# Chunked gated cross-attention followed by an integer-scaled gated feed-forward block

A Trainium2 kernel in raw Bass, and a series of changes to it. Each change is traced through the code, then its result is given.

The kernel walks over the batch rows in a software pipeline: each `step` call handles one row `f` at its front (norm, transposes, gates), one row `m` in its middle (chunk scores, decay, states) and one row `b` at its back (head norm, residual, second norm). PE does transposes and matmuls into the eight PSUM banks named `T0` to `ST`, ACT and DVE evacuate them, Pool does the `pow`, broadcast and all-reduce work, and the sync engine moves rows between HBM and the arena. All SBUF buffers are views of one arena, and many are doubled by row parity. Every cross-engine order is an explicit semaphore: a producer's `then_inc` and a consumer's wait for a count, in the row steps mostly built from `r.b`, while `Chain.link` gives DVE a wait on its own earlier instruction. After the rows, the feed-forward loops run projections in three hi/lo passes, scale the results and add the stored rows.

## The inputs

The reference program's inputs, by name, type and shape:

~~~text
x: float32 [8, 512, 256]
ctx_1024: float32 [8, 512, 256]
L0_xattn_w_igate: float32 [4, 768]
L0_xattn_b_igate: float32 [4]
L0_xattn_w_fgate: float32 [4, 768]
L0_xattn_b_fgate: float32 [4]
L0_xattn_ln_weight: float32 [256]
L0_ffn_w_gate: float32 [768, 256]
L0_ffn_w_up: float32 [768, 256]
L0_ffn_w_down: float32 [256, 768]
~~~

## The kernel

This version passes the check below. Parts that the changes do not touch are left out, as marked.

~~~python
import concourse.bass as bass
from concourse import mybir
from contextlib import ExitStack
def attention_ffn(nc, x, ctx_1024, w_igate, b_igate, w_fgate, b_fgate, ln_weight,
                  w_gate, w_up, w_down, out):
    F32, F16 = mybir.dt.float32, mybir.dt.float16
    I16, U16, I32 = mybir.dt.int16, mybir.dt.uint16, mybir.dt.int32
    ALU, ACT, AX = mybir.AluOpType, mybir.ActivationFunctionType, mybir.AxisListType.X
    RMAX = bass.bass_isa.ReduceOp.max
    ds = bass.ds
    P = 128
    B, S, H = x.shape
    NH = w_igate.shape[0]
    DH = H // NH
    NC = S // P
    KH = H // P
    HP = NH // KH
    FF = w_gate.shape[0]
    FT = FF // P
    BW = FT * S
    VA = DH + 1
    QMAX = 32767.0
    WBLOCK, WQMAX = 32, 7.0
    LN_EPS, NORM_EPS, MIN_SCALE = 1e-5, 1e-6, 1e-12
    NEGATIVE_TOP = 0.279
    W_AT = {1: 0, 2: NH, 3: 3 * NH}
    E_AT = 6 * NH
    N_AT = 9 * NH
    ARGS = 13 * NH
    h_dram = nc.dram_tensor("h_rows", [B, S, H], F32, kind="Internal").ap()
    with ExitStack() as stack:
        def sem(name):
            return stack.enter_context(nc.semaphore(name))
        ARENA = 53200
        arena = stack.enter_context(nc.sbuf_tensor("arena", [P, ARENA], F32))
# ... lines 36 to 52 left out
            def __init__(self, at, end):
                self.at, self.end = at, end
            def take(self, *dims, dt=F32):
                n = 1
                for d in dims:
                    n *= d
                v = view(self.at, *dims, dt=dt)
                self.at += (n if dt in (F32, I32) else n // 2)
                self.at += self.at % 2
                assert self.at <= self.end, (self.at, self.end)
                return v
        HALF = BW // 2
        GU_AT, GQ_AT = 0, B * BW
        XS_AT = GQ_AT + B * HALF
        KEEP_AT = XS_AT + KH * B * S
# ... lines 68 to 84 left out
        TW = BW // 3
        SIG_AT = keep.at
# ... lines 87 to 97 left out
        ctx = [at.take(NC, NH, VA) for _ in range(2)]
        q_nat = at.take(NC, H)
        qT = [at.take(KH, S) for _ in range(2)]
        kT = [at.take(KH, S) for _ in range(2)]
        gsb = at.take(NC, 2 * NH)
        nabs = at.take(NC, NH)
        e_f = at.take(NC, NH)
        l_f = at.take(NC, NH)
        logf = at.take(NC, NH)
        f_sb = at.take(NC, NH)
        a_pad = [at.take(NC, NH, P // NH) for _ in range(2)]
        m_row = at.take(S)
        g_row = at.take(S)
        m_bc = [at.take(NH, S) for _ in range(2)]
        args = at.take(ARGS)
        wexp = [at.take(ARGS) for _ in range(2)]
        dec = [at.take(NH, P) for _ in range(NC)]
        prob = [at.take(NH, P) for _ in range(2)]
        kw = at.take(3, NH, DH)
        state = at.take(KH, HP, VA)
        inter = at.take(NH, VA)
        num = [at.take(NC, NH, VA) for _ in range(2)]
        nstat = [at.take(NC, NH, 6) for _ in range(2)]
        cen = at.take(NC, H)
        x2 = cen
# ... lines 123 to 126 left out
        mhalf = at.take(NC * NH)
        ident = at.take(P)
        tri = at.take(P)
        ones = at.take(P)
# ... lines 131 to 134 left out
        w8T = misc.take(3 * KH, 2 * NH)
        wgq = misc.take(KH, 2 * NH)
        wgkv = misc.take(KH, 2 * NH)
        bias8 = misc.take(NC, 2 * NH)
        lnw = misc.take(H)
        ident16 = misc.take(P, dt=F16)
        WN = 2 * FT * H + KH * FF
        WB = WN // WBLOCK
# ... lines 143 to 151 left out
        pw2 = keep.take(4)
        amp = keep.take(4)
        psum = stack.enter_context(nc.psum_tensor("psum", [P, 8, 512], F32))
        T0, T1, G, SE, SO, OB, IB, ST = range(8)
        psum16 = psum[:, SE:SE + 2, :].bitcast(F16)
        wflat = [w.rearrange("p a b c -> p (a b c)") for w in (wgT, wuT, wdT)]
        w_parts = [wflat[n // 3][:, (n % 3) * 1024:(n % 3 + 1) * 1024] for n in range(9)]
        def col(n):
            return sc[:, n:n + 1]
        names = ("const_ready gates_in bias_in w_in lnw_in "
                 "w_max_ready w_max_all w_split w_tr w_tr_out "
                 "gw_tr gw_sb gw_ready "
                 "ln1_var ln1_rstd ln1_nm ln1_out ktr k_out qtr q_out gates_ps gates_row gates_tr gates_sb "
                 "nabs_ready logf_e logf_l logf_ready fsum_ps f_out a_ready a_tr m_scan m_bcast "
                 "m_masked m_nat args_ready wexp_ready "
                 "scores dec_ready prob_ready intra kw_ready state_ps state_sb inter_ps num_ready "
                 "norm_var norm_rstd norm_ready heads_out scaled_ready h_ready ln2_var ln2_rstd ln2_nm ln2_out "
                 "x2tr x2_out x2_max "
                 "xmax_row xmax_all x16_ready xhi_ready xs_ready mm_gate gate_out gate_max "
                 "gmax_row gmax_all gate_scale top_q top_sig top_ready flag_ready "
                 "all_q all_sig all_sq all_p all_max pmax_row pmax_all p_scale "
                 "gq_ready sig_ready sq_ready p_ready mm_up up_out up_max umax_row umax_all up_scale "
                 "uq_ready o_ready o_max omax_row omax_all o_scale o_int o_hi o_split mm_down down_out "
                 "lnw_ready ctx_ready held "
                 "chain_w chain_a chain_b chain_c chain_f "
# ... lines 177 to 180 left out
        START = {"x2tr": 2, "x2_max": 1, "heads_out": 1, "x2_out": 2}
        h_back = [sem(f"h_back{p}") for p in range(2)]
        y_stored = [sem(f"y_stored{p}") for p in range(2)]
        def wait(eng, sm, value):
            if isinstance(value, int) and value <= 0:
                return
            if isinstance(sm, str):
                eng.wait_ge(s[sm], value + START.get(sm, 0))
            else:
                eng.wait_ge(sm, value)
        def hold(eng):
            eng.sem_inc(s["held"], 1)
        def row_of(t, r, c):
            return t[:, ds(r.b, 1), c, :].rearrange("p o h -> p (o h)")
        class Chain:
            def __init__(self, eng, name, base=0):
                self.eng, self.name, self.base, self.n = eng, name, base, 0
            def link(self, ins):
                self.n += 1
                ins.then_inc(s[self.name], 1)
                self.eng.wait_ge(s[self.name], self.base + self.n)
        class Row:
            def __init__(self, half, par):
                self.b, self.half, self.par = 2 * half + par, half, par
        def steps(eng, step):
            step(Row(0, 0), None, None)
            step(Row(0, 1), Row(0, 0), None)
            with eng.Fori(0, B // 2 - 1) as i:
                step(Row(i + 1, 0), Row(i, 1), Row(i, 0))
                step(Row(i + 1, 1), Row(i + 1, 0), Row(i, 1))
            step(None, Row(B // 2 - 1, 1), Row(B // 2 - 1, 0))
            step(None, None, Row(B // 2 - 1, 1))
        block = stack.enter_context(nc.Block())
        @block.sync
        def _(sp):
            for name, n in START.items():
                sp.sem_inc(s[name], n)
            def load_x(first, n, done):
                sp.dma_start(xh[:, first:first + n].rearrange("p b c h -> p (b c) h"),
                             x[first:first + n].rearrange("b (c p) h -> p (b c) h", p=P)).then_inc(done, 16)
            def load_ctx(r):
                sp.dma_start(c_nat[r.par], ctx_1024[ds(r.b, 1)].rearrange("o (c p) h -> p (o c) h", p=P))\
                    .then_inc(ctx_in[r.par], 16)
# ... lines 224 to 233 left out
            def reload(r, half):
                wait(sp, "kw_ready", 3 * (r.b + 1))
                hold(sp)
                wait(sp, "ktr", 2 * (r.b + 1))
                hold(sp)
                wait(sp, "ctx_ready", r.b + 1)
                hold(sp)
                load_ctx(Row(half, r.par))
            def store_h(r):
                wait(sp, "h_ready", r.b + 1)
                hold(sp)
                sp.dma_start(h_dram[ds(r.b, 1)].rearrange("o (c p) h -> p (o c) h", p=P),
                             xh[:, ds(r.b, 1)].rearrange("p o c h -> p (o c) h")).then_inc(s["h_stored"], 16)
# ... lines 247 to 258 left out
            def fetch(b, p):
                sp.dma_start(h_back_buf[p], h_dram[ds(b, 1)].rearrange("o (c p) h -> p (o c) h", p=P))\
                    .then_inc(h_back[p], 16)
            def store_y(b, p):
                sp.wait_ge(s["down_out"], 2 * (b + 1) + 4)
                hold(sp)
                sp.dma_start(out[ds(b, 1)].rearrange("o (c p) h -> p (o c) h", p=P), y_buf[p])\
                    .then_inc(y_stored[p], 16)
# ... lines 267 to 280 left out
        def _(pool):
# ... lines 282 to 308 left out
            def front(r):
                pool.wait_ge(s["ln1_var"], r.b + 1)
                wait(pool, "ln1_out", r.b)
                hold(pool)
                pool.tensor_tensor(out=rs1, in0=v1, in1=mhalf[:, 0:NC], op=ALU.pow)\
                    .then_inc(s["ln1_rstd"], 1)
            def front_max(r):
                pool.wait_ge(s["m_scan"], r.b + 1)
                wait(pool, "dec_ready", NC * (r.b - 1))
                hold(pool)
                for h in range(NH):
                    last = pool.partition_broadcast(m_bc[r.par][:, h, :],
                                                    m_row[h * (P // NH):h * (P // NH) + 1, :])
                last.then_inc(s["m_bcast"], 1)
                pool.wait_ge(s["m_bcast"], r.b + 1)
                hold(pool)
                v = m_bc[r.par].rearrange("p h (c t) -> p (h c) t", t=P)
                pool.affine_select(out=v, in_=v, compare_op=ALU.is_ge, fill=1e30, base=0,
                                   pattern=[[0, NH * NC], [1, P]], channel_multiplier=-1)\
                    .then_inc(s["m_masked"], 1)
            def back_norm(r):
                pool.wait_ge(s["norm_var"], r.b + 1)
                hold(pool)
                pool.tensor_tensor(out=t6.rearrange("p a b -> p (a b)"),
                                   in0=t5.rearrange("p a b -> p (a b)"), in1=mhalf, op=ALU.pow)\
                    .then_inc(s["norm_rstd"], 1)
                pool.wait_ge(s["lnw_ready"], 1)
                pool.wait_ge(s["heads_out"], r.b + 1 + START["heads_out"])
                hold(pool)
                pool.tensor_tensor(out=cen, in0=cen, in1=lnw.unsqueeze(1).to_broadcast([P, NC, H]),
                                   op=ALU.mult).then_inc(s["scaled_ready"], 1)
            def back_rstd(r):
                pool.wait_ge(s["ln2_var"], r.b + 1)
                hold(pool)
                pool.tensor_tensor(out=rs2, in0=v2, in1=mhalf[:, 0:NC], op=ALU.pow)\
                    .then_inc(s["ln2_rstd"], 1)
            pool.wait_ge(s["lnw_in"], 16)
            pool.tensor_scalar(lnw, lnw, 1.0, None, ALU.add).then_inc(s["lnw_ready"], 1)
            def step(f, m, b):
                if f:
                    front(f)
                if b:
                    back_norm(b)
                if b:
                    back_rstd(b)
                    pool.wait_ge(s["ln2_rstd"], b.b + 1)
                    hold(pool)
                if f:
                    front_max(f)
                if f and not m:
                    pool.wait_ge(s["m_masked"], 1)
                    pool.wait_ge(s["w_max_ready"], 1)
                    pool.partition_all_reduce(pw2[:, 0:3], tmx[:, 0:3], P, RMAX).then_inc(s["w_max_all"], 1)
                    pool.wait_ge(s["w_max_all"], 1)
            steps(pool, step)
            def reduce_all(col, src, n, row, done, v=1):
                pool.wait_ge(s[row], v)
                pool.partition_all_reduce(sc[:, col:col + n], sc[:, src:src + n], P, RMAX)\
                    .then_inc(s[done], 1)
# ... lines 368 to 375 left out
        def _(act):
            act.preload_act_table_set("natural_log_exp_and_others")
            def weights_out():
                for n in range(9):
                    act.wait_ge(s["w_tr"], n + 1)
                    nc.scalar.activation(w_parts[n], psum16[:, n % 2, :], ACT.Copy)\
                        .then_inc(s["w_tr_out"], 1)
            def front_ln(r):
                act.wait_ge(s["ln1_nm"], r.b + 1)
                wait(act, "qtr", 2 * r.b)
                hold(act)
                for c in range(NC):
                    last = nc.scalar.activation(q_nat[:, c, :], row_of(xh, r, c), ACT.Identity,
                                                scale=rs1[:, c:c + 1], bias=nm1[:, c:c + 1])
                last.then_inc(s["ln1_out"], 1)
            def front_q(r):
                wait(act, "inter_ps", 3 * (r.b - 1))
                wait(act, "scores", NC * (r.b - 1))
                for k in range(KH):
                    act.wait_ge(s["qtr"], 2 * r.b + k + 1)
                    nc.scalar.activation(qT[r.par][:, k, :], psum[:, T0 + k, :], ACT.Copy)\
                        .then_inc(s["q_out"], 1)
            def front_ctx(r):
                act.wait_ge(ctx_in[r.par], 16 * (r.half + 1))
                wait(act, "intra", NC * (r.b - 1))
                nc.scalar.activation(ctx[r.par].rearrange("p c h v -> p (c h) v")[:, :, 0:DH],
                                     c_nat[r.par].rearrange("p c (h d) -> p (c h) d", d=DH), ACT.Copy)\
                    .then_inc(s["ctx_ready"], 1)
            def front_grow(r):
                act.wait_ge(s["gates_ps"], r.b + 1)
                wait(act, "gates_tr", r.b)
                nc.scalar.activation(g_row[0:2 * NH, :], psum[0:2 * NH, G, :], ACT.Copy)\
                    .then_inc(s["gates_row"], 1)
            def front_logf(r):
                act.wait_ge(s["nabs_ready"], r.b + 1)
                nc.scalar.activation(e_f, nabs, ACT.Exp).then_inc(s["logf_e"], 1)
                act.wait_ge(s["logf_e"], r.b + 1)
                wait(act, "logf_ready", r.b)
                nc.scalar.activation(l_f, e_f, ACT.Ln, bias=1.0).then_inc(s["logf_l"], 1)
            def front_exp(r):
                act.wait_ge(s["args_ready"], r.b + 1)
                wait(act, "num_ready", NC * (r.b - 1))
                wait(act, "kw_ready", 3 * (r.b - 1))
                wait(act, "norm_var", r.b - 1)
                nc.scalar.activation(wexp[r.par], args, ACT.Exp).then_inc(s["wexp_ready"], 1)
            def decay(r, c):
                if c == 0:
                    act.wait_ge(s["m_masked"], r.b + 1)
                wait(act, "prob_ready", 2 * (NC * (r.b - 1) + c + 1))
                for h in range(NH):
                    last = nc.scalar.activation(dec[c][:, h, :], m_bc[r.par][:, h, c * P:(c + 1) * P],
                                                ACT.Exp, scale=-1.0, bias=a_pad[r.par][:, c, h, 0:1])
                last.then_inc(s["dec_ready"], 1)
            def state_out(r, i):
                act.wait_ge(s["state_ps"], 3 * r.b + i)
                wait(act, "inter_ps", 3 * r.b + i - 1)
                for j in range(HP):
                    rows = slice(j * DH, (j + 1) * DH)
                    v = psum[rows, ST, 0:KH * HP * VA].rearrange("p (k j v) -> p k j v", k=KH, j=HP)
                    last = nc.scalar.activation(state[rows, :, j, :], v[:, :, j, :], ACT.Copy,
                                                scale=DH ** -0.5)
                last.then_inc(s["state_sb"], 1)
            def back_heads(r):
                act.wait_ge(s["norm_ready"], r.b + 1)
                wait(act, "x2tr", 2 * r.b)
                wait(act, "x2_max", r.b)
                for c in range(NC):
                    for h in range(NH):
                        last = nc.scalar.activation(cen[:, c, h * DH:(h + 1) * DH], num[r.par][:, c, h, 0:DH],
                                                    ACT.Identity, scale=gg[:, c, h:h + 1],
                                                    bias=gm[:, c, h:h + 1])
                last.then_inc(s["heads_out"], 1)
            def back_ln(r):
                act.wait_ge(s["ln2_nm"], r.b + 1)
                hold(act)
                for c in range(NC):
                    last = nc.scalar.activation(x2[:, c, :], row_of(xh, r, c), ACT.Identity,
                                                scale=rs2[:, c:c + 1], bias=nm2[:, c:c + 1])
                last.then_inc(s["ln2_out"], 1)
            def back_x2(r):
                for k in range(KH):
                    wait(act, "x2tr", 2 * r.b + k + 1)
                    hold(act)
                    nc.scalar.activation(x2T[:, k, ds(r.b * S, S)], psum[:, T0 + k, :], ACT.Copy)\
                        .then_inc(s["x2_out"], 1)
            def step(f, m, b):
                if m:
                    decay(m, 0)
                    decay(m, 1)
                if f:
                    front_ln(f)
                if m:
                    decay(m, 2)
                    state_out(m, 1)
                if f:
                    front_q(f)
                    front_ctx(f)
                    front_grow(f)
                if b:
                    back_heads(b)
                if m:
                    decay(m, 3)
                    state_out(m, 2)
                if f:
                    front_logf(f)
                if m:
                    state_out(m, 3)
                if b:
                    back_ln(b)
                    back_x2(b)
# ... lines 486 to 490 left out
            def evacuate(tb, t, mm, done):
                act.wait_ge(s[mm], 3 * tb + t + 1)
                hold(act)
                nc.scalar.activation(gu[:, tb, t * TW:(t + 1) * TW],
                                     psum[:, 2 * t:2 * t + 2, :].rearrange("p a b -> p (a b)"),
                                     ACT.Copy).then_inc(s[done], 1)
            with act.Fori(0, B) as tb:
                for t in range(3):
# ... lines 499 to 503 left out
            with act.If(act.value_load(flag[0:1, 0:1]) > 0):
                with act.Fori(0, B) as tb:
                    for t in range(3):
                        act.wait_ge(s["all_q"], 3 * tb + t + 1)
                        hold(act)
                        nc.scalar.activation(sig[0], gq[:, tb, t * TW:(t + 1) * TW], ACT.Sigmoid,
                                             scale=col(16)).then_inc(s["all_sig"], 1)
# ... lines 511 to 536 left out
            with act.Fori(0, B // 2) as i:
                for p in range(2):
# ... lines 539 to 541 left out
                    nc.scalar.activation(o16[:, p, :], gu[:, b, :], ACT.Copy, scale=col(45))\
                        .then_inc(s["o_int"], 1)
        @block.tensor
        def _(pe):
            pe.wait_ge(s["const_ready"], 2)
            pe.wait_ge(s["gates_in"], 32)
            for k in range(3 * KH):
                last = nc.tensor.transpose(psum[:, G, k * 2 * NH:(k + 1) * 2 * NH],
                                           w8[0:2 * NH, k * P:(k + 1) * P], ident[0:2 * NH, 0:2 * NH])
            last.then_inc(s["gw_tr"], 1)
            def turn_weights():
                pe.wait_ge(s["w_split"], 1)
                n = 0
                for w in range(3):
                    nk, nt = (KH, FT) if w < 2 else (FT, KH)
                    width = H if w < 2 else FF
                    for part in (w_hi, w_lo):
                        for k in range(nk):
                            for t in range(nt):
                                if n % 8 == 0 and n >= 16:
                                    pe.wait_ge(s["w_tr_out"], n // 8 - 1)
                                at_t = w * FT * H + t * width + k * P
                                last = nc.tensor.transpose(psum16[:, (n // 8) % 2, (n % 8) * P:(n % 8 + 1) * P],
                                                           part[:, at_t:at_t + P], ident16)
                                n += 1
                                if n % 8 == 0:
                                    last.then_inc(s["w_tr"], 1)
            def front_k(r):
                pe.wait_ge(ctx_in[r.par], 16 * (r.half + 1))
                wait(pe, "q_out", 2 * r.b)
                wait(pe, "x2_out", 2 * (r.b - 2))
                for k in range(KH):
                    for c in range(NC):
                        last = nc.tensor.transpose(psum[:, T0 + k, c * P:(c + 1) * P],
                                                   c_nat[r.par][:, c, k * P:(k + 1) * P], ident)
                    last.then_inc(s["ktr"], 1)
            def front_q(r):
                pe.wait_ge(s["ln1_out"], r.b + 1)
                for k in range(KH):
                    pe.wait_ge(s["k_out"], 2 * r.b + k + 1)
                    for c in range(NC):
                        last = nc.tensor.transpose(psum[:, T0 + k, c * P:(c + 1) * P],
                                                   q_nat[:, c, k * P:(k + 1) * P], ident)
                    last.then_inc(s["qtr"], 1)
            def front_kgates(r):
                pe.wait_ge(s["gw_ready"], 1)
                pe.wait_ge(s["k_out"], 2 * (r.b + 1))
                wait(pe, "args_ready", r.b)
                for k in range(KH):
                    nc.tensor.matmul(psum[0:2 * NH, G, :], wgkv[:, k, :], kT[r.par][:, k, :],
                                     start=k == 0, stop=False)
            def front_gates(r):
                for k in range(KH):
                    pe.wait_ge(s["q_out"], 2 * r.b + k + 1)
                    last = nc.tensor.matmul(psum[0:2 * NH, G, :], wgq[:, k, :], qT[r.par][:, k, :],
                                            start=False, stop=k == KH - 1)
                last.then_inc(s["gates_ps"], 1)
            def front_gtr(r):
                pe.wait_ge(s["gates_row"], r.b + 1)
                hold(pe)
                for c in range(NC):
                    last = nc.tensor.transpose(psum[:, G, c * 2 * NH:(c + 1) * 2 * NH],
                                               g_row[0:2 * NH, c * P:(c + 1) * P], ident[0:2 * NH, 0:2 * NH])
                last.then_inc(s["gates_tr"], 1)
            def front_fsum(r):
                pe.wait_ge(s["logf_ready"], r.b + 1)
                to = psum[:, G, 0:NC * NH].rearrange("p (c h) -> p c h", h=NH)
                nc.tensor.matmul(to, tri, logf, start=True, stop=False)
                for c in range(NC - 1):
                    last = nc.tensor.matmul(to[:, c + 1:NC, :], ones,
                                            logf[:, c:c + 1, :].to_broadcast([P, NC - 1 - c, NH]),
                                            start=False, stop=c == NC - 2)
                last.then_inc(s["fsum_ps"], 1)
            def front_atr(r):
                pe.wait_ge(s["a_ready"], r.b + 1)
                for c in range(NC):
                    last = nc.tensor.transpose(psum[:, G, c * P:(c + 1) * P],
                                               a_pad[r.par][:, c, :, :].rearrange("p h z -> p (h z)"), ident)
                last.then_inc(s["a_tr"], 1)
            def front_mnat(r):
                pe.wait_ge(s["m_scan"], r.b + 1)
                for c in range(NC):
                    last = nc.tensor.matmul(psum[:, G, c * NH:(c + 1) * NH], m_row[:, c * P:(c + 1) * P],
                                            hsel, start=True, stop=True)
                last.then_inc(s["m_nat"], 1)
            def scores(r, c):
                if c == 0:
                    pe.wait_ge(s["ctx_ready"], r.b + 1)
                    pe.wait_ge(s["q_out"], 2 * (r.b + 1))
                wait(pe, "prob_ready", 2 * (NC * r.b + c))
                at_c = slice(c * P, (c + 1) * P)
                for k in range(KH):
                    for j in range(HP):
                        rows = slice(j * DH, (j + 1) * DH)
                        last = nc.tensor.matmul(psum[:, SE + j, k * P:(k + 1) * P], kT[r.par][rows, k, at_c],
                                                qT[r.par][rows, k, at_c], start=True, stop=True)
                last.then_inc(s["scores"], 1)
            def intra(r, c):
                pe.wait_ge(s["prob_ready"], 2 * (NC * r.b + c + 1))
                wait(pe, "num_ready", NC * r.b + c)
                for h in range(NH):
                    last = nc.tensor.matmul(psum[:, OB, h * VA:(h + 1) * VA], prob[c % 2][:, h, :],
                                            ctx[r.par][:, c, h, :], start=True, stop=True)
                last.then_inc(s["intra"], 1)
            def states(r, i):
                pe.wait_ge(s["kw_ready"], 3 * r.b + i)
                wait(pe, "state_sb", 3 * r.b + i - 1)
                for k in range(KH):
                    for c in range(i):
                        heads = slice(k * HP, (k + 1) * HP)
                        last = nc.tensor.matmul(psum[:, ST, k * HP * VA:(k + 1) * HP * VA],
                                                kw[:, c, heads, :].rearrange("p h d -> p (h d)"),
                                                ctx[r.par][:, c, heads, :].rearrange("p h d -> p (h d)"),
                                                start=c == 0, stop=c == i - 1)
                last.then_inc(s["state_ps"], 1)
            def inter_(r, c):
                pe.wait_ge(s["state_sb"], 3 * r.b + c)
                wait(pe, "num_ready", NC * r.b + c)
                for k in range(KH):
                    last = nc.tensor.matmul(psum[:, IB, k * HP * VA:(k + 1) * HP * VA],
                                            qT[r.par][:, k, c * P:(c + 1) * P],
                                            state[:, k, :, :].rearrange("p h d -> p (h d)"),
                                            start=True, stop=True)
                last.then_inc(s["inter_ps"], 1)
            def back_x2(r):
                pe.wait_ge(s["ln2_out"], r.b + 1)
                for k in range(KH):
                    for c in range(NC):
                        last = nc.tensor.transpose(psum[:, T0 + k, c * P:(c + 1) * P],
                                                   x2[:, c, k * P:(k + 1) * P], ident)
                    last.then_inc(s["x2tr"], 1)
            def step(f, m, b):
                if f:
                    front_k(f)
                if m:
                    scores(m, 0)
                    intra(m, 0)
                    scores(m, 1)
                    states(m, 1)
                if f:
                    front_q(f)
                    front_kgates(f)
                if m:
                    inter_(m, 1)
                    intra(m, 1)
                    scores(m, 2)
                    states(m, 2)
                if f:
                    front_gates(f)
                if m:
                    inter_(m, 2)
                    intra(m, 2)
                    scores(m, 3)
                if f:
                    front_gtr(f)
                if m:
                    states(m, 3)
                if f:
                    front_fsum(f)
                if m:
                    inter_(m, 3)
                    intra(m, 3)
                if f:
                    front_atr(f)
                if b:
                    back_x2(b)
                if f:
                    front_mnat(f)
# ... lines 710 to 712 left out
            PASSES = ((0, 0), (0, 1), (1, 0))
            def project(tb, wT, mm, out_done, before):
                for t in range(3):
                    pe.wait_ge(s[out_done], 3 * tb + t + 1 + before)
                    for m in (2 * t, 2 * t + 1):
                        n = 0
                        for wp, xp in PASSES:
                            for k in range(KH):
                                last = nc.tensor.matmul(psum[:, m, :], wT[:, wp, k, m * P:(m + 1) * P],
                                                        xs[:, xp, k, ds(tb * S, S)],
                                                        start=n == 0, stop=n == 3 * KH - 1)
                                n += 1
                    last.then_inc(s[mm], 1)
# ... lines 726 to 754 left out
        def _(dve):
            V = nc.vector
# ... lines 757 to 775 left out
            def split_weights():
# ... lines 777 to 782 left out
                for w in range(3):
                    cols = slice(w * FT * H, (w + 1) * FT * H)
                    last = V.tensor_scalar(w_hi[:, cols], w_nat[:, cols], amp[:, w:w + 1], None, ALU.mult)
                cw.link(last)
                for w in range(3):
                    cols = slice(w * FT * H, (w + 1) * FT * H)
                    last = V.scalar_tensor_tensor(w_lo[:, cols], w_nat[:, cols], amp[:, w:w + 1], w_hi[:, cols],
                                                  ALU.mult, ALU.subtract)
                last.then_inc(s["w_split"], 1)
            def front_stats(r, ch):
# ... lines 793 to 798 left out
                ch.link(last)
                wait(dve, "ln1_out", r.b)
                hold(dve)
                for c in range(NC):
                    last = V.bn_aggr(mv1[:, c, :], st1[:, c, :])
                ch.link(last)
                V.tensor_scalar(v1, mv1[:, :, 1], LN_EPS, None, ALU.add).then_inc(s["ln1_var"], 1)
            def front_nm(r):
                dve.wait_ge(s["ln1_rstd"], r.b + 1)
                V.scalar_tensor_tensor(nm1, mv1[:, :, 0], -1.0, rs1, ALU.mult, ALU.mult)\
                    .then_inc(s["ln1_nm"], 1)
            def front_k(r):
                wait(dve, "scores", NC * (r.b - 1))
                for k in range(KH):
                    dve.wait_ge(s["ktr"], 2 * r.b + k + 1)
                    V.tensor_copy(kT[r.par][:, k, :], psum[:, T0 + k, :]).then_inc(s["k_out"], 1)
            def front_gates(r):
                dve.wait_ge(s["gates_tr"], r.b + 1)
                dve.wait_ge(s["bias_in"], 16 * 2 * NC)
                V.tensor_tensor(gsb, psum[:, G, 0:NC * 2 * NH].rearrange("p (c g) -> p c g", g=2 * NH),
                                bias8, ALU.add)\
                    .then_inc(s["gates_sb"], 1)
                dve.wait_ge(s["gates_sb"], r.b + 1)
                f = gsb[:, :, NH:2 * NH]
                V.scalar_tensor_tensor(nabs, f, -1.0, f, ALU.mult, ALU.min)\
                    .then_inc(s["nabs_ready"], 1)
            def front_logf(r):
                dve.wait_ge(s["logf_l"], r.b + 1)
                V.scalar_tensor_tensor(logf, gsb[:, :, NH:2 * NH], 0.0, l_f, ALU.min, ALU.subtract)\
                    .then_inc(s["logf_ready"], 1)
            def front_a(r):
                dve.wait_ge(s["fsum_ps"], r.b + 1)
                wait(dve, "dec_ready", NC * (r.b - 1))
                fsum = psum[:, G, 0:NC * NH].rearrange("p (c h) -> p c h", h=NH)
                V.tensor_copy(f_sb, fsum)
                V.tensor_tensor(a_pad[r.par][:, :, :, 0], gsb[:, :, 0:NH], fsum, ALU.subtract)\
                    .then_inc(s["a_ready"], 1)
            def front_scan(r):
                dve.wait_ge(s["a_tr"], r.b + 1)
                wait(dve, "m_bcast", r.b)
                V.tensor_tensor_scan(m_row, psum[:, G, :], zeros[:, 0:1].to_broadcast([P, S]), -3.0e38, ALU.max, ALU.add)\
                    .then_inc(s["m_scan"], 1)
            def front_args(r, ch):
# ... lines 842 to 852 left out
                V.scalar_tensor_tensor(args[:, N_AT:ARGS].rearrange("p (c h) -> p c h", h=NH),
                                       mn, -1.0, f_sb, ALU.mult, ALU.subtract).then_inc(s["args_ready"], 1)
            def probs(r, c):
                dve.wait_ge(s["scores"], NC * r.b + c + 1)
                dve.wait_ge(s["dec_ready"], NC * r.b + c + 1)
                wait(dve, "intra", NC * r.b + c - 1)
                for j in range(HP):
                    V.scalar_tensor_tensor(prob[c % 2].rearrange("p (k j) t -> p j k t", j=HP)[:, j],
                                           psum[:, SE + j, 0:KH * P].rearrange("p (k t) -> p k t", t=P),
                                           DH ** -0.5,
                                           dec[c].rearrange("p (k j) t -> p j k t", j=HP)[:, j],
                                           ALU.mult, ALU.mult).then_inc(s["prob_ready"], 1)
            def weigh_keys(r, i):
                if i == 1:
                    dve.wait_ge(s["wexp_ready"], r.b + 1)
                    dve.wait_ge(ctx_in[r.par], 16 * (r.half + 1))
                wait(dve, "state_ps", 3 * r.b + i - 1)
                w = wexp[r.par][:, W_AT[i]:W_AT[i] + i * NH].rearrange("p (n o) -> p n o", o=1)
                V.tensor_tensor(kw.rearrange("p c h d -> p (c h) d")[:, 0:i * NH, :],
                                c_nat[r.par].rearrange("p c (h d) -> p (c h) d", d=DH)[:, 0:i * NH, :],
                                w.to_broadcast([P, i * NH, DH]), ALU.mult).then_inc(s["kw_ready"], 1)
# ... lines 874 to 905 left out
                ch.link(V.tensor_tensor(t3, rr, rr, ALU.mult))
                ch.link(V.scalar_tensor_tensor(t4, t4, 0.25, t3, ALU.mult, ALU.mult))
                V.tensor_scalar(t5, t4, LN_EPS, None, ALU.add).then_inc(s["norm_var"], 1)
            def norm_factors(r, ch):
                dve.wait_ge(s["norm_rstd"], r.b + 1)
                ch.link(V.tensor_tensor(gg, rr, t6, ALU.mult))
                V.scalar_tensor_tensor(gm, t2, -1.0, gg, ALU.mult, ALU.mult).then_inc(s["norm_ready"], 1)
            def residual(r, ch):
                dve.wait_ge(s["scaled_ready"], r.b + 1)
                row = xh[:, ds(r.b, 1)].rearrange("p o c h -> p (o c) h")
                V.tensor_tensor(row, cen, row, ALU.add).then_inc(s["h_ready"], 1)
                dve.wait_ge(s["h_ready"], r.b + 1)
                hold(dve)
                for c in range(NC):
                    last = V.bn_stats(st2[:, c, :], row_of(xh, r, c))
                ch.link(last)
                hold(dve)
                for c in range(NC):
                    last = V.bn_aggr(mv2[:, c, :], st2[:, c, :])
                ch.link(last)
                V.tensor_scalar(v2, mv2[:, :, 1], LN_EPS, None, ALU.add).then_inc(s["ln2_var"], 1)
            def back_nm(r):
                dve.wait_ge(s["ln2_rstd"], r.b + 1)
                V.scalar_tensor_tensor(nm2, mv2[:, :, 0], -1.0, rs2, ALU.mult, ALU.mult)\
                    .then_inc(s["ln2_nm"], 1)
            def largest(r):
                dve.wait_ge(s["ln2_out"], r.b + 1)
                V.tensor_reduce(xmax[:, ds(r.b, 1)], x2.rearrange("p c h -> p (c h)"), AX, ALU.max,
                                apply_absolute_value=True).then_inc(s["x2_max"], 1)
            NA, NB, NCB = 2, NC - 1 + NC, 9
            def step(f, m, b):
# ... lines 937 to 941 left out
                if m:
                    probs(m, 0)
                if b:
                    normalise(b, cc)
# ... lines 946 to 948 left out
                if m:
                    weigh_keys(m, 1)
                    numerators(m, 0, cb)
                    probs(m, 1)
                if b:
                    norm_factors(b, cc)
                if m:
                    weigh_keys(m, 2)
                    numerators(m, 1, cb)
                    probs(m, 2)
                if f:
                    front_gates(f)
                if m:
                    weigh_keys(m, 3)
                if f:
                    front_logf(f)
                if m:
                    numerators(m, 2, cb)
                    probs(m, 3)
                if f:
                    front_a(f)
                if b:
                    residual(b, cc)
                if f:
                    front_scan(f)
                if b:
                    back_nm(b)
                if m:
                    numerators(m, 3, cb)
                if b:
                    largest(b)
                if f and not m:
                    prepare_weights()
                if f:
                    front_args(f, ca)
                if f and not m:
                    split_weights()
                assert not f or ca.n == NA, ca.n
# ... lines 987 to 1013 left out
            with dve.Fori(0, B) as tb:
                dve.wait_ge(s["gate_out"], 3 * tb + 3 + 3)
                hold(dve)
                V.tensor_reduce(gmax[:, 0, ds(tb, 1)], gu[:, tb, :], AX, ALU.max)
                V.tensor_reduce(gmax[:, 1, ds(tb, 1)], gu[:, tb, :], AX, ALU.min).then_inc(s["gate_max"], 1)
# ... lines 1019 to 1102 left out
            def split(b, p):
                dve.wait_ge(s["o_int"], b + 1)
                V.tensor_copy(os_[:, 2 * p, :], o16[:, p, :]).then_inc(s["o_hi"], 1)
                dve.wait_ge(s["o_hi"], b + 1)
                V.tensor_tensor(os_[:, 2 * p + 1, :], o16[:, p, :], os_[:, 2 * p, :],
                                ALU.subtract).then_inc(s["o_split"], 1)
            def result(i, p):
                dve.wait_ge(h_back[p], 16 * (i + 1))
                dve.wait_ge(y_stored[p], 16 * (i + 1))
                for half in range(2):
                    dve.wait_ge(s["mm_down"], 2 * (2 * i + p) + half + 1)
                    cols = slice(2 * half, 2 * half + 2)
                    V.scalar_tensor_tensor(y_buf[p][:, cols, :].rearrange("p c h -> p (c h)"),
                                           psum[:, 2 * p + half, :], col(48),
                                           h_back_buf[p][:, cols, :].rearrange("p c h -> p (c h)"),
                                           ALU.mult, ALU.add).then_inc(s["down_out"], 1)
# ... lines 1119 to 1126 left out
_INS = ["x", "ctx_1024", "L0_xattn_w_igate", "L0_xattn_b_igate", "L0_xattn_w_fgate", "L0_xattn_b_fgate",
        "L0_xattn_ln_weight", "L0_ffn_w_gate", "L0_ffn_w_up", "L0_ffn_w_down"]
def kernel(**inputs):
# ... lines 1130 to 1135 left out
    for name in _INS:
        a = _np.ascontiguousarray(inputs[name])
        arrays[f"in_{name}"] = a
        args.append(nc.dram_tensor(f"in_{name}", a.shape, _mybir.dt.from_np(a.dtype), kind="ExternalInput").ap())
    shape = inputs["x"].shape
    y = nc.dram_tensor("out_y", shape, _mybir.dt.float32, kind="ExternalOutput").ap()
# ... lines 1142 to 1145 left out
~~~

## The check

Each version is built for the chip and then run in the instruction-level simulator with its race detector on. The run must end, and the outputs must be finite and agree with the reference within bounds. A version can fail by a data race (a PSUM bank conflict among them), a semaphore race, a deadlock, NaN or inf, wrong values, a read of memory that it has not written, or a refusal by the build. The simulator fills memory that was never written with NaN and refuses most reads of bytes that still belong to an earlier tile.

## Change 1, to the kernel above

~~~diff
--- before.py
+++ after.py
@@ -107,7 +107,6 @@
         f_sb = at.take(NC, NH)
         a_pad = [at.take(NC, NH, P // NH) for _ in range(2)]
         m_row = at.take(S)
-        g_row = at.take(S)
         m_bc = [at.take(NH, S) for _ in range(2)]
         args = at.take(ARGS)
         wexp = [at.take(ARGS) for _ in range(2)]
@@ -401,11 +400,6 @@
                 nc.scalar.activation(ctx[r.par].rearrange("p c h v -> p (c h) v")[:, :, 0:DH],
                                      c_nat[r.par].rearrange("p c (h d) -> p (c h) d", d=DH), ACT.Copy)\
                     .then_inc(s["ctx_ready"], 1)
-            def front_grow(r):
-                act.wait_ge(s["gates_ps"], r.b + 1)
-                wait(act, "gates_tr", r.b)
-                nc.scalar.activation(g_row[0:2 * NH, :], psum[0:2 * NH, G, :], ACT.Copy)\
-                    .then_inc(s["gates_row"], 1)
             def front_logf(r):
                 act.wait_ge(s["nabs_ready"], r.b + 1)
                 nc.scalar.activation(e_f, nabs, ACT.Exp).then_inc(s["logf_e"], 1)
@@ -470,7 +464,6 @@
                 if f:
                     front_q(f)
                     front_ctx(f)
-                    front_grow(f)
                 if b:
                     back_heads(b)
                 if m:
@@ -583,26 +576,19 @@
                         last = nc.tensor.transpose(psum[:, T0 + k, c * P:(c + 1) * P],
                                                    q_nat[:, c, k * P:(k + 1) * P], ident)
                     last.then_inc(s["qtr"], 1)
-            def front_kgates(r):
+            def front_gates(r):
                 pe.wait_ge(s["gw_ready"], 1)
-                pe.wait_ge(s["k_out"], 2 * (r.b + 1))
+                pe.wait_ge(s["q_out"], 2 * (r.b + 1))
                 wait(pe, "args_ready", r.b)
-                for k in range(KH):
-                    nc.tensor.matmul(psum[0:2 * NH, G, :], wgkv[:, k, :], kT[r.par][:, k, :],
-                                     start=k == 0, stop=False)
-            def front_gates(r):
-                for k in range(KH):
-                    pe.wait_ge(s["q_out"], 2 * r.b + k + 1)
-                    last = nc.tensor.matmul(psum[0:2 * NH, G, :], wgq[:, k, :], qT[r.par][:, k, :],
-                                            start=False, stop=k == KH - 1)
+                for c in range(NC):
+                    to = psum[:, G, c * 2 * NH:(c + 1) * 2 * NH]
+                    at_c = slice(c * P, (c + 1) * P)
+                    for k in range(KH):
+                        nc.tensor.matmul(to, qT[r.par][:, k, at_c], wgq[:, k, :], start=k == 0, stop=False)
+                    for k in range(KH):
+                        last = nc.tensor.matmul(to, kT[r.par][:, k, at_c], wgkv[:, k, :],
+                                                start=False, stop=k == KH - 1)
                 last.then_inc(s["gates_ps"], 1)
-            def front_gtr(r):
-                pe.wait_ge(s["gates_row"], r.b + 1)
-                hold(pe)
-                for c in range(NC):
-                    last = nc.tensor.transpose(psum[:, G, c * 2 * NH:(c + 1) * 2 * NH],
-                                               g_row[0:2 * NH, c * P:(c + 1) * P], ident[0:2 * NH, 0:2 * NH])
-                last.then_inc(s["gates_tr"], 1)
             def front_fsum(r):
                 pe.wait_ge(s["logf_ready"], r.b + 1)
                 to = psum[:, G, 0:NC * NH].rearrange("p (c h) -> p c h", h=NH)
@@ -680,7 +666,6 @@
                     states(m, 1)
                 if f:
                     front_q(f)
-                    front_kgates(f)
                 if m:
                     inter_(m, 1)
                     intra(m, 1)
@@ -692,9 +677,6 @@
                     inter_(m, 2)
                     intra(m, 2)
                     scores(m, 3)
-                if f:
-                    front_gtr(f)
-                if m:
                     states(m, 3)
                 if f:
                     front_fsum(f)
@@ -813,7 +795,7 @@
                     dve.wait_ge(s["ktr"], 2 * r.b + k + 1)
                     V.tensor_copy(kT[r.par][:, k, :], psum[:, T0 + k, :]).then_inc(s["k_out"], 1)
             def front_gates(r):
-                dve.wait_ge(s["gates_tr"], r.b + 1)
+                dve.wait_ge(s["gates_ps"], r.b + 1)
                 dve.wait_ge(s["bias_in"], 16 * 2 * NC)
                 V.tensor_tensor(gsb, psum[:, G, 0:NC * 2 * NH].rearrange("p (c g) -> p c g", g=2 * NH),
                                 bias8, ALU.add)\
~~~

The change computes the gates directly with positions on partitions in `front_gates`, dropping `g_row`, `front_grow`, `front_kgates` and `front_gtr`, and makes DVE wait on `gates_ps`. Two things are to be checked: whether each chunk's accumulation in bank `G` survives the `start` flags of the other chunks, and whether `kT`, `qT` and bank `G` are ready under the waits on `q_out` and `args_ready`.

Chunk `c` fills columns `c * 2 * NH` to `(c + 1) * 2 * NH` of bank `G` with four matmuls; only the first has `start=k == 0` true. By the Trainium skill's page "PSUM — Partial Sum Buffer", such a start clears the written-bits of the whole 2 KiB bank, not its data. Chunk 1's start comes after all four matmuls of chunk 0, and PE completes matmuls in program order. None of the later chunks adds into chunk 0's columns, so its sum stays. The layout, positions on partitions and `(c g)` along the row, is the one DVE adds to `bias8`.

ACT raises `q_out` twice per row, each copy behind a `qtr`. PE's own `front_q` waited for `k_out` up to `2 * r.b + 2` before those transposes, so `q_out` at `2 * (r.b + 1)` covers `qT` and `kT`. For bank `G`, `args_ready` at `r.b` comes from the end of `front_args`, behind `front_gates`, `front_a` and `front_scan` of the previous row on DVE's strict FIFO queue. DVE's new read waits for `gates_ps`, and `front_fsum` overwrites only after `logf_ready`, which follows `gates_sb`.

Verdict: it passes the check.

Result: the version passed the check.

## Change 2, on top of change 1

This one passes the check and is taken as given; a later change starts from it.

~~~diff
--- before.py
+++ after.py
@@ -160,7 +160,7 @@
         names = ("const_ready gates_in bias_in w_in lnw_in "
                  "w_max_ready w_max_all w_split w_tr w_tr_out "
                  "gw_tr gw_sb gw_ready "
-                 "ln1_var ln1_rstd ln1_nm ln1_out ktr k_out qtr q_out gates_ps gates_row gates_tr gates_sb "
+                 "ln1_var ln1_rstd ln1_nm ln1_out ktr k_out qtr q_out gates_ps gates_sb "
                  "nabs_ready logf_e logf_l logf_ready fsum_ps f_out a_ready a_tr m_scan m_bcast "
                  "m_masked m_nat args_ready wexp_ready "
                  "scores dec_ready prob_ready intra kw_ready state_ps state_sb inter_ps num_ready "
@@ -897,7 +897,6 @@
                 row = xh[:, ds(r.b, 1)].rearrange("p o c h -> p (o c) h")
                 V.tensor_tensor(row, cen, row, ALU.add).then_inc(s["h_ready"], 1)
                 dve.wait_ge(s["h_ready"], r.b + 1)
-                hold(dve)
                 for c in range(NC):
                     last = V.bn_stats(st2[:, c, :], row_of(xh, r, c))
                 ch.link(last)
~~~

## Change 3, on top of change 2

~~~diff
--- before.py
+++ after.py
@@ -350,8 +350,6 @@
                     back_norm(b)
                 if b:
                     back_rstd(b)
-                    pool.wait_ge(s["ln2_rstd"], b.b + 1)
-                    hold(pool)
                 if f:
                     front_max(f)
                 if f and not m:
@@ -897,6 +895,7 @@
                 row = xh[:, ds(r.b, 1)].rearrange("p o c h -> p (o c) h")
                 V.tensor_tensor(row, cen, row, ALU.add).then_inc(s["h_ready"], 1)
                 dve.wait_ge(s["h_ready"], r.b + 1)
+                hold(dve)
                 for c in range(NC):
                     last = V.bn_stats(st2[:, c, :], row_of(xh, r, c))
                 ch.link(last)
~~~

The change puts `hold(dve)` back before the `bn_stats` loop in `residual` and removes Pool's wait on `ln2_rstd` and its `hold(pool)` after `back_rstd`. Two things are to be checked: whether every reader of `rs2` is still ordered after the `pow` that writes it, and whether `front_max` needs only its own waits before it writes `m_bc`.

Pool's `pow` in `back_rstd` writes `rs2` and raises `ln2_rstd`. DVE's `back_nm` waits for `ln2_rstd` at `r.b + 1` before reading it; ACT's `back_ln` uses it as `scale` behind `ln2_nm`, which `back_nm` raises. Both readers keep their order.

`front_max` next waits for `m_scan` and for `dec_ready` at `NC * (r.b - 1)`. DVE raises `m_scan` in `front_scan(f)`, ahead of `back_nm(b)`, its first wait on this `pow`. The `dec_ready` count covers decays of the previous step. Neither shows that the `pow` has finished. That `pow` runs on 128 partitions, so core 2 reads `v2` and `mhalf` on partitions 32-47. The broadcast for `h == 1` takes its source from `m_row` partition 32, one of core 2's own 16 but also within core 0's extended reach. The Trainium skill's page "GPSIMD Engine Reference" says consecutive Pool instructions are no barrier between Q7 cores: a core starts the next instruction when its own share is done. With the wait on `ln2_rstd` gone, another core that reaches it, such as core 0, can read that row while core 2 still reads the same 16 partitions for the `pow`, an unordered access between two Pool instructions.

Verdict: it fails with a data race.

Result: the version failed with a data race.

~~~text
RaceCondition: Serialization hazard (Pool instruction with Q7 core 2 reading SBUF partitions 32-47 then Pool instruction with Q7 core 0 reading SBUF partitions 32-47): the earlier instruction is Pool instruction #54 and engine Pool is only synchronized with Pool instructions through #53 when the current instruction issues; two Q7 cores both reading, or both writing, the same 16 SBUF partitions at the same time can corrupt data and hang the Pool engine (seen on trn2 hardware). Make the Pool engine wait for the earlier instruction's completion before it issues the current one.
Earlier instruction:
I-339 :  PL TensorTensor out=[dt.float32@arena_set+22880:[[53200, 128], [1, 4]]] in=[dt.float32@arena_set+22888:[[53200, 128], [1, 4]], dt.float32@arena_set+23036:[[53200, 128], [1, 4]]] op=AluOpType.pow  update:S[ln2_rstd]++1
Current instruction:
[cut]
~~~

## Change 4, to the kernel above

~~~diff
--- before.py
+++ after.py
@@ -813,7 +813,7 @@
                     dve.wait_ge(s["ktr"], 2 * r.b + k + 1)
                     V.tensor_copy(kT[r.par][:, k, :], psum[:, T0 + k, :]).then_inc(s["k_out"], 1)
             def front_gates(r):
-                dve.wait_ge(s["gates_tr"], r.b + 1)
+                dve.wait_ge(s["gates_ps"], r.b + 1)
                 dve.wait_ge(s["bias_in"], 16 * 2 * NC)
                 V.tensor_tensor(gsb, psum[:, G, 0:NC * 2 * NH].rearrange("p (c g) -> p c g", g=2 * NH),
                                 bias8, ALU.add)\
~~~

The change makes DVE's `front_gates` wait on `gates_ps` instead of `gates_tr` before it adds `bias8` into `gsb`. Two things are to be checked: whether bank `G` holds the gates in the layout that this add reads once `gates_ps` reaches `r.b + 1`, and whether the transposes of `front_gtr` into bank `G` are ordered against that read.

PE's `front_kgates` and `front_gates` accumulate into `psum[0:2 * NH, G, :]`: 8 gate rows on partitions 0-7, 512 positions along the row. `gates_ps` reaches `r.b + 1` with the bank in that form. DVE's add reads `psum[:, G, 0:NC * 2 * NH]`, 128 partitions by 32 columns, which is the layout only `front_gtr` makes. ACT's `front_grow` waits for the same `gates_ps` count and copies partitions 0-7 of bank `G` into `g_row`. The order between that copy and DVE's add ran through `gates_row`, `front_gtr` and `gates_tr`. With DVE no longer waiting for `gates_tr`, one increment releases both engines onto bank `G`. The Trainium skill's page "PSUM — Partial Sum Buffer" rules out two engines in one bank and quadrant at once, reads against reads included, so this pair is a race.

The transposes of `front_gtr` wait for `gates_row` alone, so their writes into bank `G` are also unordered against DVE's read, and the add can take untransposed values. Those transposes start only after ACT's copy has completed; the ACT and DVE reads, released together by `gates_ps`, collide first.

Verdict: it fails with a data race.

Result: the version failed with a data race.

~~~text
PsumBankConflict: PSUM bank conflict (core 0): DVE READ(psum) and the earlier Activation READ(psum) both use PSUM bank 2, partitions 0-31, and nothing orders them: the earlier instruction is Activation instruction #8 and engine DVE is only synchronized with Activation instructions through #6. Two engines may not access one 2048-byte PSUM bank within the same 32-partition quadrant at the same time, reads included and whether or not their bytes overlap (here partitions 0-7 on Activation and 0-127 on DVE): the bank is one single-ported RAM per partition and the hardware does not arbitrate. On trn2 the NEFF runs to completion and NRT reports TRAINIUM_NC_ERROR_TYPE_PSUM_COLLISION (NRT_EXEC_COMPLETED_WITH_ERR, code 1004), a colliding read can return corrupted data and a colliding Activation or DVE write is mostly dropped; measured for every pairing of a PE write, an Activation read or write and a DVE read or write in one block, clean across quadrants and across banks. Order the two with a semaphore wait, or put them on different banks. (neuron-cc's scheduler fences such pairs, in a pass concourse does not run; Tile serializes the accesses to each PSUM bank.)
[cut]
~~~
